# A change to a kernel

A Trainium2 kernel in raw Bass. Each change is traced through the code before it is run; then its result is given, and at the end why.

## The inputs

From the reference program:

~~~python
kernel_name = 'mk_adaln_ffn_d1_seqx_r4_5651e8'
_drawn_inputs = setup_inputs
def setup_inputs(seed: int=0):
    np.random.seed(seed)
    _w = jnp.asarray
    def _rec_inputs():
        import jax
        import jax.numpy as jnp
        _rk = jax.random.key(seed)
        x = 7.22e-05 + 1 * jax.random.normal(jax.random.fold_in(_rk, 1), (8, 512, 256), jnp.float32)
        _lenS = 512 - jax.random.randint(jax.random.fold_in(_rk, 7), (8,), 0, max(1, 512 // 4) + 1, jnp.int32)
        _lenS2 = 512 - jax.random.randint(jax.random.fold_in(_rk, 8), (8,), 0, max(1, 512 // 4) + 1, jnp.int32)
        cond_2048 = 0.997298 + 0.498944 * jax.random.normal(jax.random.fold_in(_rk, 11), (8, 512), jnp.float32)
        return (x, cond_2048)
    x, cond_2048 = _rec_inputs()
    def _L0_cond_setup():
        import jax, jax.numpy as jnp
        import numpy as np
        EPS_IN = 1e-05
        EPS_DM = 1e-08
        def _dcoef(weight, style):
            return jax.lax.rsqrt(jnp.einsum('oi,bi->bo', jnp.square(weight), jnp.square(style)) + EPS_DM)
        key = jax.random.key(seed)
        ks = jax.random.split(key, 7)
        B, S, H = (8, 256, 256)
        lim = 1.0 / np.sqrt(H)
        u = lambda k, shp: jax.random.uniform(k, shp, jnp.float32, -lim, lim)
        return {'x': jax.random.normal(ks[0], (B, S, H), jnp.float32), 'q_weight': u(ks[1], (H, H)), 'k_weight': u(ks[2], (H, H)), 'v_weight': u(ks[3], (H, H)), 'w_weight': u(ks[4], (H, H)), 'u_weight': u(ks[5], (H, H)), 'styles': jax.random.normal(ks[6], (B, 2 * H), jnp.float32) * 0.5 + 1.0, 'num_heads': 16}
    _L0_cond_all = _L0_cond_setup()
    _L0_cond_in = {k: v for k, v in _L0_cond_all.items() if k in ('q_weight', 'k_weight', 'v_weight', 'w_weight', 'u_weight')}
    del _L0_cond_all
    def _L0_ffn_setup():
        import jax, jax.numpy as jnp
        import numpy as np
        INT8_MAX = 127.0
        def _absmax_scale(x, axes):
            amax = jnp.max(jnp.abs(x), axis=axes, keepdims=True)
            return jnp.maximum(amax, 1e-12) / INT8_MAX
        key = jax.random.key(seed)
        k1, k2 = jax.random.split(key)
        lhs = jax.random.normal(k1, (4, 2048, 256), dtype=jnp.float32)
        rhs = jax.random.normal(k2, (256, 256), dtype=jnp.float32)
        return {'lhs': lhs, 'rhs': rhs}
    _L0_ffn_all = _L0_ffn_setup()
    _L0_ffn_in = {k: v for k, v in _L0_ffn_all.items() if k in ('rhs',)}
    del _L0_ffn_all
    return {'x': x, 'cond_2048': cond_2048, 'L0_cond_q_weight': _L0_cond_in['q_weight'], 'L0_cond_k_weight': _L0_cond_in['k_weight'], 'L0_cond_v_weight': _L0_cond_in['v_weight'], 'L0_cond_w_weight': _L0_cond_in['w_weight'], 'L0_cond_u_weight': _L0_cond_in['u_weight'], 'L0_ffn_rhs': _L0_ffn_in['rhs']}
def setup_inputs(seed=0):
    import zlib
    import numpy as np
    out = dict(_drawn_inputs(seed))
    spreads = {}
    factors = {}
    for name, (base, spread) in spreads.items():
        noise = np.random.default_rng([zlib.crc32(name.encode()), seed]).standard_normal(out[name].shape)
        drawn = base * np.exp(spread * noise) if base else spread * noise
        out[name] = jnp.asarray(drawn.astype(out[name].dtype))
    for name, factor in factors.items():
        out[name] = (out[name] * factor).astype(out[name].dtype)
    return out
~~~

## The kernel

This version passes the check below. Parts that the changes do not touch are left out, as marked.

~~~python
from contextlib import ExitStack
import concourse.bass as bass
from concourse import mybir
F32 = mybir.dt.float32
F32R = mybir.dt.float32r
BF16 = mybir.dt.bfloat16
I32 = mybir.dt.int32
ALU = mybir.AluOpType
ACT = mybir.ActivationFunctionType
AX = mybir.AxisListType
P = 128
INT8_MAX = 127.0
# ... lines 13 to 18 left out
WQ, WK, WV, WW, WU = range(5)
class Tally:
    def __init__(self):
        self.count = 0
# ... lines 23 to 29 stand in the diff
                [("q", a, 1), ("k", a, 1)],
                [("rhs", 0, 1), ("norms", a, 0)],
                [("fold", a, 0)],
                [("v", a, 0), ("rhs", 0, 2)]]
# ... lines 34 to 43 left out
    return [[("v", t, 1), ("v", t, 2)],
            [("v", t, 3), ("xt", a, 0), ("xt", a, 1)] + ([("yqt", y, 1)] if y >= 0 else []),
# ... lines 46 to 48 left out
            [("y", z, 1), ("norms", a, 0)],
            ffn[1] + [("fold", a, 0)],
            [("v", a, 0), ("yqt", z, 0)]]
def adaln_ffn_kernel(nc, x, cond, wq, wk, wv, ww, wu, rhs, out):
    B, S, H = x.shape
    NH, D = 16, H // 16
    KT = S // P
    HC = H // P
# ... lines 57 to 59 left out
    BIAS = NB * D
    ROWS = BIAS + 2
    HALF = P // 2
# ... lines 63 to 68 left out
    RING = 3
    NW = 3
    M_USES = NH * KT + 1
    STACK = 2 * 2 * NB * 16
# ... lines 73 to 81 stand in the diff
    USE = {key: n for n, key in enumerate(ORDER)}
    assert len(USE) == len(ORDER)
    zero_dram = nc.dram_tensor("zero_dram", (2, NP, S), F32).ap()
    rows_dram = nc.dram_tensor("rows_dram", (B, 3, H), F32).ap()
    ctx = ExitStack()
    with ctx:
        def sb(name, shape, dt=F32):
            return ctx.enter_context(nc.sbuf_tensor(name, shape, dt))
        def sem(name):
            return ctx.enter_context(nc.semaphore(name))
        ident = sb("ident", [P, P])
        ones = sb("ones", [P, P])
# ... lines 94 to 98 left out
        table = sb("table", [P, 1])
        first_batch = sb("first_batch", [B, P])
        qk_w = sb("qk_w", [P, 2, 2, HC, H], F32R)
        vs_w = sb("vs_w", [P, 2, HC, 2 * H], F32R)
# ... lines 103 to 114 left out
        rows = sb("rows", [P, 4, H])
# ... lines 116 to 122 left out
        norm_max = sb("norm_max", [P, 1])
        norm_row = sb("norm_row", [1, P])
# ... lines 125 to 154 left out
        demod_rows = o_n[:, :, :].rearrange("p k h -> p (k h)")[0:B, 0:3 * H].rearrange(
# ... lines 156 to 161 left out
        w_nat = [by_two[0][:, 0, :, :], by_two[0][:, 1, :, :], wv_nat[:, :, :], by_two[1][:, 0, :, :], by_two[1][:, 1, :, :]]
        rhs_nat = res[:, 0:HC, :]
        rhs_t = skip[:, 1, 0:HC, :]
        rhs_diag = skip[:, 1, HC, :].rearrange("p (c o) -> p c o", c=HC)
# ... lines 166 to 171 stand in the diff
        rhs_loaded, cond_loaded = sem("rhs_loaded"), sem("cond_loaded")
        first_x = [sem(f"first_x{i}") for i in range(2)]
        rows_stored, rows_loaded, style_loaded = sem("rows_stored"), sem("rows_loaded"), sem("style_loaded")
        x_loaded, res_loaded, pool_stored = sem("x_loaded"), sem("res_loaded"), sem("pool_stored")
        stack_loaded = [sem(f"stack_loaded{g}") for g in range(HC)]
        lane_loaded = [sem(f"lane_loaded{n}") for n in range(LANES)]
        shift_loaded = sem("shift_loaded")
        zero_loaded = [sem(f"zero_loaded{par}") for par in range(2)]
        pool_setup, const_ready = sem("pool_setup"), sem("const_ready")
        k_cleared = sem("k_cleared")
# ... lines 182 to 188 stand in the diff
        work_ready, work_freed = sem("work_ready"), sem("work_freed")
        wvs_ready, wd_ready = sem("wvs_ready"), sem("wd_ready")
        var_ready, rstd_ready, xn_ready, xt_ready = sem("var_ready"), sem("rstd_ready"), sem("xn_ready"), sem("xt_ready")
        hi_ready, low_ready, zero_stored = sem("hi_ready"), sem("low_ready"), sem("zero_stored")
        squares_ready, norms_summed, norms_ready = sem("squares_ready"), sem("norms_summed"), sem("norms_ready")
        flag_ready, fold_ready, v_ready = sem("flag_ready"), sem("fold_ready"), sem("v_ready")
        m_ready, m_freed = sem("m_ready"), sem("m_freed")
        shift_ready, last_stored = sem("shift_ready"), sem("last_stored")
        inverse_ready, demod_step = sem("inverse_ready"), sem("demod_step")
        st_ready, exp_done, pv_done, o_saved = sem("st_ready"), sem("exp_done"), sem("pv_done"), sem("o_saved")
        den_ready = sem("den_ready")
        o_normed, yq_ready, yqt_ready = sem("o_normed"), sem("yq_ready"), sem("yqt_ready")
        last_normed = sem("last_normed")
        res_ready, res_added = sem("res_ready"), sem("res_added")
        last_added, integers_t, product_t = sem("last_added"), sem("integers_t"), sem("product_t")
        dve_step = sem("dve_step")
        unit_ready, half_ready = sem("unit_ready"), sem("half_ready")
        spare = sem("spare")
# ... lines 207 to 214 left out
        def _(sp):
            def load_x(a):
                sp.dma_start(x_sb[:, :, :], x[a].rearrange("(k p) h -> p k h", p=P)).then_inc(x_loaded, 16)
                sp.dma_start(rows[:, 0, :], cond[a, 0:H].partition_broadcast(P)).then_inc(style_loaded, 16)
            def load_rows(a):
                sp.dma_start(rows[:, 1:4, :], rows_dram[a].partition_broadcast(P)).then_inc(rows_loaded, 16)
            def load_residual(z):
                sp.dma_start(x_res[:, :, :], x[z].rearrange("(k p) h -> p k h", p=P)).then_inc(res_loaded, 16)
            def wait(semaphore, value):
                sp.wait_ge(semaphore, value)
                sp.sem_inc(spare, 1)
# ... lines 226 to 230 left out
            def load_stack(a, n, part):
                g, is_k = n // 2, n % 2
                stack, which = (k_stack, K_PARTS) if is_k else (q_stack, Q_PARTS)
                wait((hi_ready, low_ready)[part], a * 4 + (n + 1))
                for j in range(NB):
                    if which[j] == part:
                        for e in range(2):
                            rows_of = slice(e * HALF + j * D, e * HALF + (j + 1) * D)
                            done = stack_loaded[g]
                            if a > 0:
                                done = lane_loaded[issued.count % LANES]
                                if issued.count >= LANES:
                                    wait(done, 16 * (issued.count // LANES))
                                issued.count += 1
                            sp.dma_start(stack[rows_of, a % 2, g * GP:(g + 1) * GP, :].bitcast(F32),
                                         parts[e * HALF:(e + 1) * HALF, n, part, :].bitcast(F32)).then_inc(done, 16)
            def load_shift(a):
                wait(flag_ready, a + 1)
                small = sp.value_load(flag[0:1, 0:1], min_val=0, max_val=1)
                with sp.If(small == 1):
                    sp.sem_inc(shift_loaded, SHIFT)
                with sp.Else():
# ... lines 253 to 255 left out
                    for j in range(2):
                        for e in range(2):
                            row = e * HALF + BIAS + j
                            sp.dma_start(q_stack[row:row + 1, a % 2, :, :].bitcast(F32),
                                         shift[e * NP:(e + 1) * NP, j, :].bitcast(F32)).then_inc(shift_loaded, 16)
                sp.nop()
            first = x[0].rearrange("(k p) h -> p k h", p=P)
            sp.dma_start(x_sb[:, 0:2, :], first[:, 0:2, :]).then_inc(first_x[0], 16)
            sp.dma_start(rows[:, 0, :], cond[0, 0:H].partition_broadcast(P)).then_inc(style_loaded, 16)
            sp.dma_start(x_sb[:, 2:4, :], first[:, 2:4, :]).then_inc(first_x[1], 16)
            sp.wait_ge(w_loaded[WK], 16)
            sp.wait_ge(first_x[0], 16)
            for m, w in ((WV, wv), (WW, ww), (WU, wu)):
                sp.dma_start(w_nat[m], w.rearrange("(c p) i -> p c i", p=P)).then_inc(w_loaded[m], 16)
            sp.dma_start(rhs_nat, rhs.rearrange("(c p) o -> p c o", p=P)).then_inc(rhs_loaded, 16)
            sp.wait_ge(xt_ready, 2)
            load_x(1)
            sp.wait_ge(q_cleared[0], 1)
            load_stack(0, 0, 0)
            load_stack(0, 0, 1)
            sp.wait_ge(k_cleared, 1)
            load_stack(0, 1, 1)
            load_stack(0, 2, 0)
            load_stack(0, 2, 1)
            load_stack(0, 3, 1)
            load_shift(0)
            sp.wait_ge(demod_rows_ready, 1)
            sp.dma_start(rows_dram[:, :, :], demod_rows[:, :, :]).then_inc(rows_stored, 16)
            sp.wait_ge(q_cleared[1], 1)
            sp.wait_ge(k_cleared, 2)
            sp.wait_ge(zero_stored, 16)
            for t in range(B):
                a, y = t + 1, t - 2
                if 2 <= a < B:
# ... lines 290 to 294 left out
                if a < B:
# ... lines 296 to 300 left out
                    if a + 1 < B:
                        wait(work_ready, USE[("xt", a, 1)] + 1)
                        load_x(a + 1)
                    for n in range(4):
                        for part in range(2):
                            load_stack(a, n, part)
# ... lines 307 to 310 left out
            for i in range(2):
                if i == 0:
                    sp.wait_ge(res_added, 2 * (B - 1) + 1)
                else:
                    sp.wait_ge(last_added, 1)
                sp.dma_start(out[B - 1, 2 * i * P:2 * (i + 1) * P, :].rearrange("(k p) h -> p k h", p=P),
                             res[:, 2 * i:2 * i + 2, :]).then_inc(last_stored, 16)
            sp.wait_ge(last_stored, 32)
            sp.wait_ge(pool_stored, 16 * (B - 1))
        @block.gpsimd
        def _(pool):
# ... lines 322 to 326 left out
            nc.gpsimd.memset(ones[:, :], 1.0).then_inc(const_ready, 1)
# ... lines 328 to 338 left out
            def inverse_root(a):
                pool.wait_ge(var_ready, a + 1)
                nc.gpsimd.tensor_tensor(rstd[:, :], var_eps[:, :], half[:, :].broadcast_to([P, KT]), ALU.pow
                                        ).then_inc(rstd_ready, 1)
# ... lines 343 to 365 left out
            def demodulate_output(b):
                if b == 0:
                    pool.wait_ge(first_rows, 1)
                else:
                    pool.wait_ge(rows_loaded, b * 16)
                for c in range(HC):
                    last = nc.gpsimd.tensor_tensor(w_demod[:, b % 2, c, :], ww_t[:, c, :], rows[:, 2, :], ALU.mult)
                last.then_inc(wd_ready, 1)
            def square(a, n):
                pool.wait_ge(hi_ready, a * 4 + (n + 1))
                nc.gpsimd.tensor_tensor(squares[:, n, :], parts[:, n, 0, :], parts[:, n, 0, :], ALU.mult
                                        ).then_inc(squares_ready, 1)
            def add_residual(z):
                pool.wait_ge(res_loaded, z * 16 + 16)
                for i in range(1 if z == B - 1 else 2):
                    two = slice(2 * i, 2 * i + 2)
# ... lines 382 to 384 left out
            def store(z):
                pool.wait_ge(res_added, z * 2 + 2)
                pool.sem_inc(spare, 1)
                nc.gpsimd.dma_start(out[z].rearrange("(k p) h -> p k h", p=P), res[:, :, :]).then_inc(pool_stored, 16)
            inverse_root(0)
            square(0, 0)
            square(0, 1)
# ... lines 392 to 400 stand in the diff
                if y >= 0:
                    pool.wait_ge(work_ready, USE[("y", y, 1)] + 1)
                demodulate_output(t)
                if a < B:
                    pool.wait_ge(fold_ready, a)
                    pool.sem_inc(spare, 1)
                    scale_values(a)
                    if a + 1 < B:
                        inverse_root(a + 1)
# ... lines 410 to 418 left out
        def _(act):
            act.dma_start(cond_nat, cond[:, :]).then_inc(cond_loaded, 16)
# ... lines 421 to 423 left out
            nc.scalar.activation(table[:, :], ones[:, 0:1], ACT.Sqrt)
# ... lines 425 to 428 left out
            def rounded(m, dst, done):
                nc.scalar.activation(dst, first_bank(m).rearrange("p (c o) -> p c o", c=HC), ACT.Copy).then_inc(done, 1)
# ... lines 431 to 433 left out
            def first_features(c):
                use = USE[("xt", 0, c)]
                act.wait_ge(work_ready, use + 1)
                nc.scalar.activation(x_t[:, 0, c, :], work[:, use % NW, :], ACT.Copy).then_inc(first_hi, 1)
# ... lines 438 to 450 left out
            def high_part(a, n):
# ... lines 452 to 456 left out
                else:
                    use = USE[("k" if n % 2 else "q", a, n // 2)]
                    bank = work[:, use % NW, :]
                    act.wait_ge(work_ready, use + 1)
                    wait_stack(act, a - 1, n // 2)
                scale = cols[:, a, n // 2:n // 2 + 1] if n % 2 == 0 else 1.0
                nc.scalar.activation(parts[:, n, 0, :], bank, ACT.Copy, scale=scale).then_inc(hi_ready, 1)
            def load_first_keys(n, j):
                for e in range(2):
                    rows_of = slice(e * HALF + j * D, e * HALF + (j + 1) * D)
                    act.dma_start(k_stack[rows_of, 0, n // 2 * GP:(n // 2 + 1) * GP, :].bitcast(F32),
                                  parts[e * HALF:(e + 1) * HALF, n, 0, :].bitcast(F32)).then_inc(stack_loaded[n // 2], 16)
            def exponentials(r):
                for u in (2 * r, 2 * r + 1):
# ... lines 471 to 474 left out
                    nc.scalar.activation(probs[:, r % RING, pair:pair + 2, :], scores[:, pair:pair + 2, :],
                                         ACT.Exp).then_inc(exp_done, 1)
            def save_first(pair):
# ... lines 478 to 480 left out
                nc.scalar.activation(o_raw[:, :], o_acc[:, :], ACT.Copy, scale=in_half[:, 0:1])
                nc.scalar.activation(den[:, :], o_acc[:, :], ACT.Copy, scale=in_half[:, 1:2]).then_inc(o_saved, 1)
            high_part(0, 0)
            high_part(0, 1)
            act.wait_ge(hi_ready, 2)
            act.wait_ge(k_cleared, 1)
            act.sem_inc(spare, 1)
            load_first_keys(1, 0)
            roots(slice(2 * HC, 5 * HC), 2)
            load_first_keys(1, 2)
            high_part(0, 2)
            high_part(0, 3)
# ... lines 493 to 504 stand in the diff
            for t in range(B):
                a = t + 1
                for i in range(SUPER):
# ... lines 508 to 518 left out
            for i in range(2):
                act.wait_ge(integers_t, i + 1)
                nc.scalar.activation(y_qt[:, :, 2 * i * P:2 * (i + 1) * P],
                                     scores[:, 2 + i, :].rearrange("p (c t) -> p c t", c=HC), ACT.Copy, bias=-MAGIC
                                     ).then_inc(yqt_ready, 1)
        @block.vector
        def _(dve):
            chain, taken = Tally(), Tally()
            def link(instruction):
                instruction.then_inc(dve_step, 1)
                chain.count += 1
                dve.wait_ge(dve_step, chain.count)
            def ready(*key):
                use = USE[key]
                assert use == taken.count, key
                taken.count += 1
                dve.wait_ge(work_ready, use + 1)
                return work[:, use % NW, :]
# ... lines 537 to 539 left out
            def modulate(a):
                dve.wait_ge(x_loaded, a * 16)
                dve.wait_ge(style_loaded, a * 16 + 16)
                link(nc.vector.tensor_tensor(x_sb[:, :, :], x_sb[:, :, :],
                                             rows[:, 0, :].unsqueeze(1).broadcast_to([P, KT, H]), ALU.mult))
            def measure():
                for k in range(KT):
                    last = nc.vector.bn_stats(stats[:, k, :], x_sb[:, k, :])
                link(last)
                dve.sem_inc(spare, 1)
                for k in range(KT):
                    last = nc.vector.bn_aggr(mv[:, k, :], stats[:, k, :])
                link(last)
                nc.vector.tensor_scalar(var_eps[:, :], mv[:, :, 1], EPS_NORM, None, ALU.add).then_inc(var_ready, 1)
            def normalise_x(a):
                dve.wait_ge(rstd_ready, a + 1)
                for k in range(KT):
                    last = nc.vector.tensor_scalar(x_sb[:, k, :], x_sb[:, k, :], mv[:, k, 0:1], rstd[:, k:k + 1],
                                                   ALU.subtract, ALU.mult)
                last.then_inc(xn_ready, 1)
            def features(a, c):
                split(x_t[:, 0, c, :], x_t[:, 1, c, :], ready("xt", a, c))
                dve.sem_inc(work_freed, 1)
                dve.sem_inc(xt_ready, 1)
            def low_part(a, n):
                g = n // 2
                bank = scores[:, n, :] if a == 0 else ready("k" if n % 2 else "q", a, g)
                dve.wait_ge(hi_ready, a * 4 + (n + 1))
                if n % 2:
                    nc.vector.tensor_tensor(parts[:, n, 1, :], bank, parts[:, n, 0, :], ALU.subtract
                                            ).then_inc(low_ready, 1)
                else:
                    nc.vector.scalar_tensor_tensor(parts[:, n, 1, :], bank, cols[:, a, g:g + 1],
                                                   parts[:, n, 0, :], ALU.mult, ALU.subtract
                                                   ).then_inc(low_ready, 1)
                if a > 0:
                    dve.wait_ge(low_ready, a * 4 + (n + 1))
                    dve.sem_inc(work_freed, 1)
            def skip_matrix(a):
                bank = ready("fold", a, 0).rearrange("p (c o) -> p c o", c=HC)
                split(vs_w[:, 0, :, H:2 * H], vs_w[:, 1, :, H:2 * H], bank)
                dve.sem_inc(work_freed, 1)
                dve.sem_inc(fold_ready, 1)
            def v_and_skip(b, k):
                both = ready("v", b, k)
                if k == 0 and b > 0:
                    dve.wait_ge(rows_loaded, b * 16)
                by_pair = "p (n j e d) -> p n j e d"
                for e in range(2):
                    nc.vector.tensor_tensor(
                        v_aug[:, k, :, e * D:(e + 1) * D].rearrange("p (n e j) d -> p n e j d", e=2, j=4)[:, :, e, :, :],
                        both[:, 0:H].rearrange(by_pair, e=2, j=4, d=D)[:, :, :, e, :],
                        rows[:, 1, :].rearrange(by_pair, e=2, j=4, d=D)[:, :, :, e, :], ALU.mult)
                nc.vector.tensor_tensor(skip[:, b % 2, k, :], both[:, H:2 * H], rows[:, 3, :], ALU.mult
                                        ).then_inc(v_ready, 1)
                dve.wait_ge(v_ready, b * KT + (k + 1))
# ... lines 596 to 606 stand in the diff
                link(nc.vector.tensor_reduce(bound[:, :], norm_prod[:, :, :], AX.XY, ALU.max))
                if a > 0:
                    dve.wait_ge(m_ready, a * M_USES)
                    dve.wait_ge(shift_loaded, a * SHIFT)
                nc.vector.tensor_scalar(flag[:, :], bound[:, :], SAFE_SCORE * SAFE_SCORE, None, ALU.is_le
                                        ).then_inc(flag_ready, 1)
            def row_shift(a):
                dve.wait_ge(flag_ready, a + 1)
                dve.sem_inc(spare, 1)
                small = dve.value_load(flag[0:1, 0:1], min_val=0, max_val=1)
                with dve.If(small == 1):
                    dve.sem_inc(m_freed, M_USES)
                with dve.Else():
                    for k in range(KT):
                        for h in range(NH):
                            n = k * NH + h
                            dve.wait_ge(m_ready, a * M_USES + (n + 1))
                            nc.vector.reduce_max(row_max[:, k, h:h + 1], work[:, n % NW, :], AX.X).then_inc(m_freed, 1)
                    dve.wait_ge(m_ready, a * M_USES + M_USES)
                    m_t = work[0:NH, 0, :]
                    nc.vector.tensor_scalar(shift[:, 0, :], m_t, -1.0, None, ALU.mult)
                    dve.drain()
                    nc.vector.scalar_tensor_tensor(shift[:, 1, :], m_t, -1.0, shift[:, 0, :], ALU.mult, ALU.subtract
                                                   ).then_inc(m_freed, 1)
                    dve.wait_ge(m_freed, a * M_USES + M_USES)
                    dve.sem_inc(spare, 1)
                dve.sem_inc(shift_ready, 1)
            def add_second(pair):
                dve.wait_ge(pv_done, KT * (2 * pair + 2))
                dve.wait_ge(o_saved, 2 * pair + 1)
                nc.vector.scalar_tensor_tensor(den[:, :], o_acc[:, :], in_half[:, 0:1], den[:, :], ALU.mult, ALU.add
# ... lines 638 to 660 left out
            def add_skip(z, i):
# ... lines 662 to 669 left out
                if z < B - 1:
                    dve.sem_inc(work_freed, 1)
# ... lines 672 to 691 left out
            def integers(z, i):
# ... lines 693 to 696 left out
                dve.sem_inc(work_freed, 1)
            def product(z, i):
# ... lines 699 to 711 left out
                if z < B - 1:
                    dve.sem_inc(work_freed, 1)
                dve.sem_inc(res_ready, 1)
            def right_features():
                link(nc.vector.tensor_copy(rhs_t[:, :, :], ready("rhs", 0, 0).rearrange("p (c k) -> p c k", c=HC)))
                dve.sem_inc(work_freed, 1)
# ... lines 718 to 728 left out
            def right_integers():
                nc.vector.tensor_scalar(rhs_q[:, :, :], ready("rhs", 0, 1).rearrange("p (c o) -> p c o", c=HC), MAGIC,
                                        None, ALU.subtract).then_inc(work_freed, 1)
            def right_scales():
                nc.vector.tensor_copy(rhs_scale_row[:, :], ready("rhs", 0, 2)[:, 0:H]).then_inc(work_freed, 1)
# ... lines 734 to 743 left out
            link(nc.vector.tensor_copy(cond_t[:, :, :], ready("cond", 0, 0)[:, 0:2 * HC * B].rearrange(
                "p (c b) -> p c b", b=B)))
            dve.sem_inc(work_freed, 1)
# ... lines 747 to 751 left out
            def sums(i, chunks):
# ... lines 753 to 756 left out
                dve.sem_inc(work_freed, 1)
# ... lines 758 to 760 left out
            for i in range(2):
                two = slice(2 * i, 2 * i + 2)
                dve.wait_ge(first_x[i], 16)
                link(nc.vector.tensor_tensor(x_sb[:, two, :], x_sb[:, two, :],
                                             rows[:, 0, :].unsqueeze(1).broadcast_to([P, 2, H]), ALU.mult))
# ... lines 766 to 772 left out
            sums(0, qk_chunks)
            rest(WQ, qk_w[:, 0, WQ, :, :], qk_w[:, 1, WQ, :, :], 1)
            normalise_x(0)
# ... lines 776 to 784 left out
            for c in range(HC):
                bank = ready("xt", 0, c)
                dve.wait_ge(first_hi, c + 1)
                link(nc.vector.tensor_tensor(x_t[:, 1, c, :], bank, x_t[:, 0, c, :], ALU.subtract))
                dve.sem_inc(work_freed, 1)
                dve.sem_inc(xt_ready, 1)
            rest(WK, qk_w[:, 0, WK, :, :], qk_w[:, 1, WK, :, :], 2)
            rest(WV, vs_w[:, 0, :, 0:H], vs_w[:, 1, :, 0:H], 3)
# ... lines 793 to 836 stand in the diff
                    invert(2 * z + 1)
                    v_and_skip(t, 2)
                    normalise(2 * z + 1)
                v_and_skip(t, 3)
                if t == B - 1:
# ... lines 842 to 855 left out
                    taken.count += 2
# ... lines 857 to 861 left out
                if a + 1 < B:
                    modulate(a + 1)
                    measure()
# ... lines 865 to 909 left out
        def _(pe):
            def transpose(dst, src, rows=P):
                return nc.tensor.transpose(dst, src, ident[0:rows, 0:rows])
            def claim(*key):
                use = USE[key]
                if use >= NW:
                    pe.wait_ge(work_freed, use - NW + 1)
                return work[:, use % NW, :]
# ... lines 918 to 944 left out
            def x_transposed(a, c):
# ... lines 946 to 950 left out
                last.then_inc(work_ready, 1)
            def projected(kind, a, g):
# ... lines 953 to 961 left out
                else:
                    bank, done = claim(kind, a, g), work_ready
# ... lines 964 to 968 left out
            def skip_matrix(a):
                pe.wait_ge(wvs_ready, a + 1)
                if a == 0:
                    pe.wait_ge(wu_ready, 1)
                bank = claim("fold", a, 0)
                for hc in range(HC):
                    for c in range(HC):
                        last = nc.tensor.matmul(bank[:, hc * H:(hc + 1) * H], wv_scaled[:, c, hc * P:(hc + 1) * P],
                                                wu_t[:, c, :], start=(c == 0), stop=(c == HC - 1))
                last.then_inc(work_ready, 1)
            def values(b, k):
                if k == 0:
                    pe.wait_ge(fold_ready, b + 1)
                bank = claim("v", b, k)
                operands = [(x_t[:, i, c, k * P:(k + 1) * P], vs_w[:, j, c, :])
                            for c in range(HC) for i, j in PART_PRODUCTS]
                for n, (lhs, right) in enumerate(operands):
                    last = nc.tensor.matmul(bank, lhs, right, start=(n == 0), stop=(n == len(operands) - 1))
# ... lines 987 to 1001 stand in the diff
                small = pe.value_load(flag[0:1, 0:1], min_val=0, max_val=1)
                with pe.If(small == 1):
                    pe.sem_inc(m_ready, M_USES)
                with pe.Else():
                    pe.wait_ge(work_freed, uses_done)
                    for g in range(HC):
                        wait_stack(pe, a, g)
                    for k in range(KT):
                        for h in range(NH):
                            n = k * NH + h
                            if n >= NW:
                                pe.wait_ge(m_freed, a * M_USES + (n - NW + 1))
                            rows_of = slice(h // NP * HALF, h // NP * HALF + BIAS)
                            nc.tensor.matmul(work[:, n % NW, :], q_stack[rows_of, a % 2, h % NP, k * P:(k + 1) * P],
                                             k_stack[rows_of, a % 2, h % NP, :], start=True, stop=True
                                             ).then_inc(m_ready, 1)
                    pe.wait_ge(m_freed, a * M_USES + (M_USES - 1))
                    for k in range(KT):
                        last = transpose(work[0:NH, 0, k * P:(k + 1) * P], row_max[:, k, :])
                    last.then_inc(m_ready, 1)
                    pe.wait_ge(m_freed, a * M_USES + M_USES)
                    pe.wait_ge(shift_loaded, a * SHIFT + SHIFT)
                pe.nop()
# ... lines 1025 to 1030 left out
            def output(z, i):
# ... lines 1032 to 1040 left out
                last.then_inc(work_ready, 1)
            def last_output(z, i, c):
# ... lines 1043 to 1053 left out
                last.then_inc(work_ready if c == 0 else product_t, 1)
            def quantised_transposed(z, i):
# ... lines 1056 to 1058 left out
                else:
# ... lines 1060 to 1066 left out
                    last.then_inc(work_ready, 1)
            def int_product(z, i):
# ... lines 1069 to 1071 left out
                else:
                    bank, done = claim("ffn", z, i), work_ready
                for k in range(2):
                    tok = slice((2 * i + k) * P, (2 * i + k + 1) * P)
# ... lines 1076 to 1079 left out
            def right_features():
                pe.wait_ge(rhs_loaded, 16)
                bank = claim("rhs", 0, 0)
# ... lines 1083 to 1086 left out
                last.then_inc(work_ready, 1)
            def right_integers():
                pe.wait_ge(rhs_ready, 1)
                bank = claim("rhs", 0, 1)
# ... lines 1091 to 1094 left out
                last.then_inc(work_ready, 1)
            def right_scales():
                bank = claim("rhs", 0, 2)
                for c in range(HC):
                    last = nc.tensor.matmul(bank[:, c * P:(c + 1) * P], ones[:, :], rhs_diag[:, c, :],
                                            start=True, stop=True)
                last.then_inc(work_ready, 1)
            def fill(t, i):
# ... lines 1103 to 1112 stand in the diff
                    if not last:
                        x_transposed(a, 0)
                        x_transposed(a, 1)
                    if y >= 0:
                        quantised_transposed(y, 1)
                elif i == 2:
                    if first:
# ... lines 1120 to 1138 left out
                elif i == 5:
                    if last:
                        quantised_transposed(z, 1)
                    else:
                        if first:
# ... lines 1144 to 1146 left out
                        norms_transposed(a)
                elif i == 6:
# ... lines 1149 to 1151 left out
                    else:
                        if y >= 0:
                            int_product(y, 1)
                        skip_matrix(a)
                else:
# ... lines 1157 to 1159 left out
                    else:
                        values(a, 0)
                        row_maxima(a, USE[("v", a, 0)] + 1)
                        if first:
                            right_scales()
                        else:
                            quantised_transposed(z, 0)
            def rows_of_first():
                pe.wait_ge(demod_rows_ready, 1)
                bank = claim("row", 0, 0)
                nc.tensor.matmul(bank[:, :], first_batch[:, :], demod_rows[:, 0:2, :].rearrange("b m o -> b (m o)"),
                                 start=True, stop=True).then_inc(work_ready, 1)
                bank = claim("row", 0, 1)
                nc.tensor.matmul(bank[:, 0:H], first_batch[:, :], demod_rows[:, 2, :],
                                 start=True, stop=True).then_inc(work_ready, 1)
            def keep_clock(bank, n):
                for _ in range(n):
                    nc.tensor.matmul(bank[:, 0:P], ones[:, :], ident[:, :], start=True, stop=True)
            pe.wait_ge(const_ready, 2)
            keep_clock(work[:, NW - 1, :], 8)
            pe.wait_ge(cond_loaded, 16)
            bank = claim("cond", 0, 0)
            for c in range(2 * HC):
                last = transpose(bank[:, c * B:(c + 1) * B], cond_nat[:, c * P:(c + 1) * P], rows=B)
            last.then_inc(work_ready, 1)
            keep_clock(work[:, NW - 1, :], 8)
# ... lines 1186 to 1206 left out
            bank = claim("sums", 0, 0)
            summed(bank, WQ, 0)
            summed(bank, WK, 1).then_inc(work_ready, 1)
# ... lines 1210 to 1214 left out
            bank = claim("sums", 0, 1)
            keep_clock(bank, 6)
            projected("q", 0, 0)
            projected("k", 0, 0)
            summed(bank, WV, 0)
            summed(bank, WW, 1)
# ... lines 1221 to 1231 stand in the diff
                for i, m in enumerate(ms):
# ... lines 1233 to 1243 stand in the diff
                    if i == 5 and t < B - 1:
                        norms(t + 1)
                    scores_of(r + 1)
                    fill(t, i)
            values_of(B * ROUNDS - 2)
            values_of(B * ROUNDS - 1)
            def keep_busy(n):
                for _ in range(n):
                    nc.tensor.matmul(o_acc[:, 0:P], ones[:, :], ident[:, :], start=True, stop=True)
            z = B - 1
            keep_clock(scores[:, 0, :], 12)
# ... lines 1255 to 1280 left out
~~~

## The check

Each version is built for the chip and then run in the instruction-level simulator with its race detector on. The run must end, and the outputs must be finite and agree with the reference within bounds. A version can fail by a data race, a semaphore race, a deadlock, NaN or inf, wrong values, a read of memory that it has not written, or a refusal by the build. The simulator fills memory that was never written with NaN and refuses most reads of bytes that still belong to an earlier tile. The race detector takes semaphore waits and drains, with what follows from them, as order. Queue order serves between TensorE's matmuls and transposes, except in the row-tile case below; on another engine it does not order a compute instruction's write after an earlier compute instruction's read, whatever the distance. It also counts as data races, when nothing orders them, two engines on one PSUM bank and 32-partition quadrant, reads included; two matmuls from different row tiles of one tiling mode into one bank and quadrant; and two Pool instructions in which different Q7 cores both read or both write the same 16 partitions, the cores being counted from each operand's start partition. A wait on an engine's compute instruction covers its earlier compute instructions. Most reads of SBUF or PSUM bytes last written under another tensor's name are refused, padding included.

## Change 1, to the kernel above

~~~diff
--- before.py
+++ after.py
@@ -23,7 +23,7 @@
 def step_fills(t, last):
     a, z, y = t + 1, t - 1, t - 2
     if t == 0:
-        return [[("row", 0, 0), ("row", 0, 1), ("v", t, 0), ("v", t, 1), ("v", t, 2)],
+        return [[("v", t, 0), ("v", t, 1), ("v", t, 2)],
                 [("v", t, 3), ("xt", a, 0), ("xt", a, 1)],
                 [("rhs", 0, 0)],
                 [("q", a, 0), ("k", a, 0)],
@@ -73,9 +73,8 @@
     SHIFT = 2 * 2 * 16
     LANES = 4
     LANE_HALF = 2 * 2 * NB // LANES
-    ORDER = [("cond", 0, 0), ("sums", 0, 0), ("xt", 0, 0), ("xt", 0, 1), ("sums", 0, 1), ("norms", 0, 0), ("fold", 0, 0),
-             ("rows", 0, 0), ("rows", 0, 1)]
-    PROLOGUE_USES = len(ORDER)
+    ORDER = [("cond", 0, 0), ("sums", 0, 0), ("xt", 0, 0), ("xt", 0, 1), ("sums", 0, 1), ("rows", 0, 0),
+             ("rows", 0, 1), ("fold", 0, 0), ("row", 0, 0), ("row", 0, 1)]
     for t in range(B):
         for fill in step_fills(t, B - 1):
             ORDER += fill
@@ -166,6 +165,8 @@
         scores = ctx.enter_context(nc.psum_tensor("scores", [P, 4, S], F32))
         o_acc = ctx.enter_context(nc.psum_tensor("o_acc", [P, S], F32))
         work = ctx.enter_context(nc.psum_tensor("work", [P, NW, S], F32))
+        def norms_bank(a):
+            return o_acc[:, :] if a == 0 else work[:, USE[("norms", a, 0)] % NW, :]
         def first_bank(m):
             return scores[:, m, :] if m < 4 else o_acc[:, :]
         w_loaded = [sem(f"w_loaded{m}") for m in range(5)]
@@ -182,7 +183,7 @@
         q_cleared = [sem(f"q_cleared{par}") for par in range(2)]
         demod_summed, root_ready, demod_ready = sem("demod_summed"), sem("root_ready"), sem("demod_ready")
         weight_ready, w_sq_ready, rhs_ready = sem("weight_ready"), sem("w_sq_ready"), sem("rhs_ready")
-        first_rows = sem("first_rows")
+        first_rows, first_norms = sem("first_rows"), sem("first_norms")
         cond_ready, split_hi, split_done = sem("cond_ready"), sem("split_hi"), sem("split_done")
         first_ready, first_hi, wu_ready, ww_ready = sem("first_ready"), sem("first_hi"), sem("wu_ready"), sem("ww_ready")
         cols_ready, demod_rows_ready = sem("cols_ready"), sem("demod_rows_ready")
@@ -392,9 +393,9 @@
             demodulation()
             pool.wait_ge(w_loaded[WV], 16)
             scale_values(0)
+            inverse_root(1)
             nc.gpsimd.memset(k_stack[:, 1, :, :].bitcast(F32), 1.0).then_inc(k_cleared, 1)
             nc.gpsimd.memset(q_stack[:, 1, :, :].bitcast(F32), 0.0).then_inc(q_cleared[1], 1)
-            inverse_root(1)
             pool.wait_ge(ww_ready, 1)
             for t in range(B):
                 a, y = t + 1, t - 2
@@ -493,12 +494,12 @@
             act.wait_ge(hi_ready, 4)
             act.sem_inc(spare, 1)
             load_first_keys(3, 0)
-            load_first_keys(3, 2)
-            nc.scalar.activation(table[:, :], ones[:, 0:1], ACT.Exp)
             use = USE[("fold", 0, 0)]
             act.wait_ge(work_ready, use + 1)
             nc.scalar.activation(vs_w[:, 0, :, H:2 * H], work[:, use % NW, :].rearrange("p (c o) -> p c o", c=HC), ACT.Copy
                                  ).then_inc(first_hi, 1)
+            nc.scalar.activation(table[:, :], ones[:, 0:1], ACT.Exp)
+            load_first_keys(3, 2)
             act.wait_ge(zero_stored, 16)
             act.wait_ge(half_ready, 1)
             act.sem_inc(spare, 1)
@@ -596,11 +597,14 @@
                 dve.sem_inc(work_freed, 1)
             def largest_norms(a):
                 dve.wait_ge(norms_summed, a + 1)
-                nc.vector.reduce_max(norm_max[:, :], work[:, USE[("norms", a, 0)] % NW, :], AX.X
-                                     ).then_inc(norms_ready, 1)
+                nc.vector.reduce_max(norm_max[:, :], norms_bank(a), AX.X).then_inc(norms_ready, 1)
             def bound_flag(a):
-                link(nc.vector.tensor_copy(norm_row[:, :], ready("norms", a, 0)[0:1, 0:P]))
-                dve.sem_inc(work_freed, 1)
+                if a == 0:
+                    dve.wait_ge(first_norms, 1)
+                    link(nc.vector.tensor_copy(norm_row[:, :], norms_bank(a)[0:1, 0:P]))
+                else:
+                    link(nc.vector.tensor_copy(norm_row[:, :], ready("norms", a, 0)[0:1, 0:P]))
+                    dve.sem_inc(work_freed, 1)
                 by_group = norm_row[:, :].rearrange("o (g w) -> o g w", g=HC)
                 link(nc.vector.tensor_tensor(norm_prod[:, :, :], by_group[:, :, 0:HG], by_group[:, :, 32:32 + HG],
                                              ALU.mult))
@@ -793,44 +797,44 @@
             dve.wait_ge(cols_ready, 1)
             low_part(0, 0)
             low_part(0, 1)
+            modulate(1)
             sums(1, other_chunks)
             dve.wait_ge(root_ready, 2)
             nc.vector.reciprocal(demod[:, other_chunks, :], demod[:, other_chunks, :]).then_inc(inverse_ready, 1)
+            measure()
             with nc.allow_low_precision("only for the bound of the scores"):
                 for n in (2, 3):
                     dve.wait_ge(hi_ready, n + 1)
                     nc.vector.tensor_tensor(squares[:, n, :], parts[:, n, 0, :], parts[:, n, 0, :], ALU.mult
                                             ).then_inc(squares_ready, 1)
-            low_part(0, 2)
-            low_part(0, 3)
-            largest_norms(0)
-            bound_flag(0)
-            bank = ready("fold", 0, 0).rearrange("p (c o) -> p c o", c=HC)
-            dve.wait_ge(first_hi, HC + 1)
-            link(nc.vector.tensor_tensor(vs_w[:, 1, :, H:2 * H], bank, vs_w[:, 0, :, H:2 * H], ALU.subtract))
-            dve.sem_inc(work_freed, 1)
-            dve.sem_inc(fold_ready, 1)
             link(nc.vector.tensor_copy(demod_rows[:, 0:2, :],
                                        ready("rows", 0, 0)[0:B, :].rearrange("b (m o) -> b m o", m=2)))
             dve.sem_inc(work_freed, 1)
             link(nc.vector.tensor_copy(demod_rows[:, 2, :], ready("rows", 0, 1)[0:B, 0:H]))
             dve.sem_inc(work_freed, 1)
             dve.sem_inc(demod_rows_ready, 1)
-            row_shift(0)
-            modulate(1)
-            measure()
+            low_part(0, 2)
+            largest_norms(0)
+            bank = ready("fold", 0, 0).rearrange("p (c o) -> p c o", c=HC)
+            dve.wait_ge(first_hi, HC + 1)
+            link(nc.vector.tensor_tensor(vs_w[:, 1, :, H:2 * H], bank, vs_w[:, 0, :, H:2 * H], ALU.subtract))
+            dve.sem_inc(work_freed, 1)
+            dve.sem_inc(fold_ready, 1)
+            bound_flag(0)
             link(nc.vector.tensor_copy(rows[:, 1:3, :], ready("row", 0, 0).rearrange("p (m o) -> p m o", m=2)))
             dve.sem_inc(work_freed, 1)
             link(nc.vector.tensor_copy(rows[:, 3, :], ready("row", 0, 1)[:, 0:H]))
             dve.sem_inc(work_freed, 1)
             dve.sem_inc(first_rows, 1)
+            v_and_skip(0, 0)
+            low_part(0, 3)
+            row_shift(0)
             for t in range(B):
                 a, z, y = t + 1, t - 1, t - 2
                 if t == 0:
-                    v_and_skip(t, 0)
                     v_and_skip(t, 1)
+                    normalise_x(1)
                     v_and_skip(t, 2)
-                    normalise_x(1)
                 else:
                     add_second(2 * z + 1)
                     v_and_skip(t, 1)
@@ -987,15 +991,14 @@
                 last.then_inc(work_ready, 1)
             def norms(a):
                 pe.wait_ge(squares_ready, a * 4 + 4)
-                bank = claim("norms", a, 0)
+                bank = norms_bank(0) if a == 0 else claim("norms", a, 0)
                 for n in range(4):
                     last = nc.tensor.matmul(bank[32 * n:32 * (n + 1), :], head_ones[:, :], squares[:, n, :],
                                             start=True, stop=True)
                 last.then_inc(norms_summed, 1)
             def norms_transposed(a):
                 pe.wait_ge(norms_ready, a + 1)
-                bank = work[:, USE[("norms", a, 0)] % NW, :]
-                transpose(bank[0:1, 0:P], norm_max[:, :]).then_inc(work_ready, 1)
+                transpose(norms_bank(a)[0:1, 0:P], norm_max[:, :]).then_inc(first_norms if a == 0 else work_ready, 1)
             def row_maxima(a, uses_done):
                 pe.wait_ge(flag_ready, a + 1)
                 pe.sem_inc(spare, 1)
@@ -1103,10 +1106,8 @@
                 a, z, y = t + 1, t - 1, t - 2
                 first, last = t == 0, t == B - 1
                 if i == 0:
-                    if first:
-                        rows_of_first()
-                        values(t, 0)
-                    values(t, 1)
+                    if not first:
+                        values(t, 1)
                     values(t, 2)
                 elif i == 1:
                     values(t, 3)
@@ -1221,11 +1222,6 @@
             summed(bank, WU, 2).then_inc(work_ready, 1)
             projected("q", 0, 1)
             projected("k", 0, 1)
-            pe.wait_ge(work_freed, USE[("norms", 0, 0)] - NW + 1)
-            keep_clock(work[:, USE[("norms", 0, 0)] % NW, :], 6)
-            norms(0)
-            norms_transposed(0)
-            skip_matrix(0)
             pe.wait_ge(demod_ready, 1)
             for n, ms in enumerate(((WV, WW), (WU,))):
                 bank = claim("rows", 0, n)
@@ -1233,11 +1229,18 @@
                     for g in range(HC):
                         last = transpose(bank[0:B, i * H + g * P:i * H + (g + 1) * P], demod[:, m * HC + g, :])
                 last.then_inc(work_ready, 1)
-            row_maxima(0, PROLOGUE_USES)
+            skip_matrix(0)
+            norms(0)
+            rows_of_first()
+            norms_transposed(0)
+            values(0, 0)
+            row_maxima(0, USE[("v", 0, 0)] + 1)
             for t in range(B):
                 for i in range(SUPER):
                     r = t * ROUNDS + 2 * i
                     scores_of(r)
+                    if r == 0:
+                        values(0, 1)
                     if r > 0:
                         values_of(r - 2)
                         values_of(r - 1)
~~~

### Trace

1. The hunks, in order.
   - `step_fills` t=0 drops ("row",0,0), ("row",0,1).
   - `ORDER` drops ("norms",0,0), moves rows before fold, and appends row.
   - `norms_bank` puts norms of batch 0 in `o_acc`.
   - There is a new semaphore `first_norms`.
   - Pool: `inverse_root(1)` moves before the two memsets.
   - ACT: the fold copy moves before the Exp table load and `load_first_keys(3, 2)`.
   - DVE: `bound_flag(0)` reads `o_acc`. The prologue is reordered; `low_part(0, 3)` and `row_shift(0)` come last, and `normalise_x(1)` comes before `v_and_skip(0,2)`.
   - PE: `norms`, `norms_transposed` and `fill` change. The prologue runs rows, fold, norms, row, transposed norms, values(0,0), row maxima. `values(0, 1)` follows `scores_of(0)`.

2. Slot numbers. The new uses are cond 0, sums 1, xt 2 and 3, sums 4, rows 5 and 6, fold 7, row 8 and 9, v(0,0..3) 10 to 13, xt(1,0) 14. DVE calls `ready` for rows, rows, fold, row, row, v(0,0), then v(0,1), v(0,2), v(0,3): 5 to 13 in turn, so `assert use == taken.count` holds. PE claims in the same order. The waits `use - NW + 1` are 3, 4, 5, 6, 7 for uses 5 to 9, 8 for v(0,0), 9 for v(0,1) and 10 for v(0,2). Each asks for a slot three uses back, which DVE frees earlier in its own order. The counts agree.

3. Can the new prologue deadlock? PE waits `demod_ready`. DVE issues the second reciprocal before `measure()`, and nothing after that reciprocal is printed as needed by demodulation. `skip_matrix(0)` needs `wvs_ready`, which Pool gives before `inverse_root(1)`. `norms(0)` needs `squares_ready` 4, and DVE squares 2 and 3 stand before the rows copies. `rows_of_first` needs `demod_rows_ready`, issued before `low_part(0, 2)`. DVE's `largest_norms(0)` needs `norms_summed` 1, which PE gives before `rows_of_first`. ACT's fold copy gives `first_hi` for the DVE subtraction. `first_norms` follows `norms_ready`. `row_maxima(0, 11)` waits for 11 frees only in the Else branch, and DVE frees v(0,0), the eleventh, before `row_shift(0)`. No cycle appears.

4. Are `modulate(1)` and `measure()` safe earlier? `load_x(1)` waits `xt_ready` 2, and DVE waits `x_loaded` 16 and `style_loaded` 32. `mv` is overwritten after `normalise_x(0)` read it. The work_ready for xt follows PE's transposes of the normalised x, so those reads have finished before DVE goes on. `var_eps` was read by Pool before `rstd_ready` 1, which DVE waited for. Pool's new write of `rstd` waits `var_ready` 2, and that increment covers earlier DVE instructions. `normalise_x(1)` waits `rstd_ready` 2 and its `x_sb` readers in `measure` are linked. This closes.

5. `o_acc` as the norms bank. Its earlier occupant is `first_bank(4)`, weight WU. `skip_matrix(0)` runs before `norms(0)` and holds `pe.wait_ge(wu_ready, 1)`, whose name matches the evacuation of that bank; the evacuating line is left out. `norms(0)` writes four 32-partition column tiles of the whole bank before DVE's `reduce_max`. PE overwrites row 0 only after `norms_ready`. DVE copies the row after `first_norms`. The next user is `values_of(0)` at r=2, after `row_maxima(0)` waited `flag_ready` 1, which comes after the linked copy. The row is written and read under one name.

6. Early users of `rows` and `skip`. `rows[:, 1:4]` is copied through `link` before `v_and_skip(0, 0)`, which writes `skip[:, 0, ...]`; `rhs_t` lies in `skip[:, 1, ...]`. PE waits `fold_ready` 1 in `values(0, 0)`. This closes.

7. The scores banks. For a=0, `low_part` reads `bank = scores[:, n, :] if a == 0`, so n=3 reads bank 3 on VectorE. The first scores overwrite these banks: `exponentials(r)` reads `scores[:, pair:pair + 2, :]` for `u in (2 * r, 2 * r + 1)`, with 16 rounds for 64 head-and-key-tile banks. One round therefore fills four banks, and `scores_of(0)` reaches bank 3. What orders that write after the DVE read?

8. Before the change, DVE ran `low_part(0, 2)`, `low_part(0, 3)`, `largest_norms(0)`, `bound_flag(0)`. PE's `row_maxima(0)` waits `flag_ready` 1, and that increment on a later DVE instruction covered both low parts. After the change `bound_flag(0)` precedes `v_and_skip(0, 0)` and `low_part(0, 3)`. `flag_ready` 1 covers n=2 but not n=3.

9. Other covers for n=3:
   - `values(0, 0)` waits `fold_ready` 1 and `work_freed` 8, both before `low_part(0, 3)` on DVE.
   - `row_maxima` with small flag only does `pe.sem_inc(m_ready, M_USES)`. The Else branch waits for both stack groups and for DVE's row maxima, so it would cover; the small branch does not.
   - `hi_ready` 4 covers only ACT's read.
   - `values(0, 1)`, with `work_freed` 9, comes after `scores_of(0)`.
   - `stack_loaded[0]` is fed by n=0 and n=1 only; `low_ready` 4 gates `load_stack(0, 3, 1)`, which feeds `stack_loaded[1]`.

10. The body of `scores_of` is left out. Its first rounds use the first group of the stacks, so a group 0 wait leaves bank 3 uncovered. A wait on both groups, or on `low_ready` 4, at r=0 would close it, and no printed line shows one. The flag branch depends on data: the bound is over the largest norms of q and k with uniform weights, so whether it is small is not settled here. The separate small branch and the move of `low_part(0, 3)` past the flag both suggest scores starting before group 1 is complete.

11. What such an overlap means: the Trainium skill's PSUM page says a TensorE write and a VectorE read of one bank and quadrant at once collide, and nothing arbitrates. The detector counts an unordered pair whatever the timing. ACT's moved fold copy and delayed group 1 key loads only delay `stack_loaded[1]`, so they add no order for bank 3.

12. Weighing. Slot counts, deadlock, `o_acc`, `x_sb` and `rstd` close. The remaining place is PE's write of scores bank 3 in round 0 against DVE's `low_part(0, 3)`: the reorder removes the cover that `flag_ready` gave, and no printed wait replaces it on the small-flag path. The forecast is a data race on that PSUM bank, with the hidden body of `scores_of` as the main doubt.

Verdict before the run: it fails with a data race (chance of passing: 32 in 100).

### Result

The version failed with a data race.

~~~text
PsumBankConflict: PSUM bank conflict (core 0): DVE READ(scores) and the earlier Activation READ(scores) both use PSUM bank 3, partitions 0-31, and nothing orders them: the earlier instruction is Activation instruction #34 and engine DVE is only synchronized with Activation instructions through #29.
Prior Instruction I-1311 : ACT Activation wait:S[st_ready]>=2 out=[dt.float32@probs_set+1024:[[6144, 128], [1, 1024]]] in=[dt.float32@scores_set+1024:[[2048, 128], [1, 1024]], 0, 1, 0] func=ActivationFunctionType.Exp  update:S[exp_done]++1
Current Instruction I-2319 : DVE TensorTensor wait:S[hi_ready]>=4 out=[dt.float32r@parts_set+3584:[[4096, 128], [1, 512]]] in=[dt.float32@scores_set+1536:[[2048, 128], [1, 512]], dt.float32r@parts_set+3072:[[4096, 128], [1, 512]]] op=AluOpType.subtract  update:S[low_ready]++1
~~~

## Trying a fix

Steps 7 to 10 found it. DVE's `hi_ready>=4` subtract is `low_part(0, 3)` reading scores bank 3; ACT's `st_ready>=2` Exp is round 0's upper pair. Their missing order passes through PE, so PE must wait for `low_ready` 4, which keeps the new DVE order.

~~~diff
--- before.py
+++ after.py
@@ -1235,4 +1235,5 @@
             norms_transposed(0)
             values(0, 0)
+            pe.wait_ge(low_ready, 4)
             row_maxima(0, USE[("v", 0, 0)] + 1)
             for t in range(B):
~~~

All four low parts finish before PE writes any score, and ACT's Exp follows through `st_ready`. DVE needs only `values(0, 0)` and `hi_ready` 4 to reach the fourth low part, both given earlier, so no cycle forms. The fifth increment of `low_ready` needs later PE projections, so the count is safe. The main risk is a second fault in the reordered prologue that this race hid. Chance of passing: 80 in 100.

The patched version passed the check.

The run confirms that `low_ready` 4 supplies the missing order; the patched version was not run on a chip. It cures the fault and keeps the DVE order. "PE must wait" is too strong: `low_part(0, 3)` before `bound_flag(0)` is another place. "DVE needs only" is false: `first_hi`, `norms_summed`, `first_norms` and the row banks also stand before it. The wait also stands before `row_maxima(0, ...)`, which touches no scores bank; placed after that call, it would still come before every score.

## Why change 1 failed

The deciding rule, from the check and the Trainium skill's PSUM page, is that two engines on one bank and quadrant have to be ordered, reads included. Before the change, `flag_ready` 1 came after both low parts on DVE and gave that order by position; the change moved `low_part(0, 3)` behind it.

A chip could be harmed, if the two accesses meet: that page measures such a pair of reads as a `PSUM_COLLISION` that mostly returns wrong data. A read this late can also find scores in place of the key projection.

The trace in hindsight. Step 8 decided it: `flag_ready` 1 "covers n=2 but not n=3". Steps 9 and 10 then found no printed cover on the small-flag branch.

Step 12 named PE's write against DVE's read. The message names ACT's read, one engine further along the same missing order; the pair with PE is not reported.

Step 10 rested on the left-out body of `scores_of` and on an inference about the flag branch. The failing run settles that nothing in the hidden lines ordered bank 3, and the patched version passed with that one wait added, so no second fault showed.

To carry over. When an access to a reused PSUM bank moves later on its engine, check whether the increment that admits the bank's next users still comes after that access, or whether another wait orders them.
